# A change to a kernel

A Trainium2 kernel in Tile for eight cores. Each change is traced through the code before it is run; then its result is given, and at the end why.

## The reference

~~~python
import numpy as np
import jax
import jax.numpy as jnp
def _softmax(x, axis=-1):
    return jax.nn.softmax(x, axis=axis)
def _gelu(x):
    return jax.nn.gelu(x, approximate=True)
def _silu(x):
    return jax.nn.silu(x)
def _sigmoid(x):
    return jax.nn.sigmoid(x)
def _layernorm(x, axis=-1, eps=1e-05):
    m = jnp.mean(x, axis=axis, keepdims=True)
    v = jnp.var(x, axis=axis, keepdims=True)
    return (x - m) / jnp.sqrt(v + eps)
def _scatter_add(tgt, idx, src, axis=0):
    return tgt.at[idx].add(src)
def _segment_sum(src, seg, n):
    return jax.ops.segment_sum(src, seg, n)
kernel_name = 'mk_sandwich_d1_jaxref_r4_15874d'
def setup_float32(seed: int=0):
    np.random.seed(seed)
    _w = jnp.asarray
    def _L0_attn_setup():
        import jax, jax.numpy as jnp
        import numpy as np
        import math
        D_MODEL = 1024
        NUM_HEADS = 32
        NUM_KV_HEADS = 8
        HEAD_DIM = D_MODEL // NUM_HEADS
        GROUP = NUM_HEADS // NUM_KV_HEADS
        SEQ_LEN = 512
        BATCH = 2
        ROPE_THETA = 10000.0
        def apply_rope(x, start_pos=0):
            b, h, s, hd = x.shape
            inv_freq = 1.0 / ROPE_THETA ** (jnp.arange(0, hd, 2, dtype=jnp.float32) / hd)
            pos = jnp.arange(start_pos, start_pos + s, dtype=jnp.float32)
            ang = pos[:, None] * inv_freq[None, :]
            cos = jnp.cos(ang).astype(x.dtype)
            sin = jnp.sin(ang).astype(x.dtype)
            xr = x[..., 0::2]
            xi = x[..., 1::2]
            out_r = xr * cos - xi * sin
            out_i = xr * sin + xi * cos
            return jnp.stack([out_r, out_i], axis=-1).reshape(b, h, s, hd)
        key = jax.random.key(0)
        ks = jax.random.split(key, 5)
        qkv_dim = HEAD_DIM * (NUM_HEADS + 2 * NUM_KV_HEADS)
        scale = 1.0 / math.sqrt(D_MODEL)
        return {'x': jax.random.normal(ks[0], (BATCH, SEQ_LEN, D_MODEL), jnp.float32), 'w_qkv': jax.random.normal(ks[1], (qkv_dim, D_MODEL), jnp.float32) * scale, 'b_qkv': jax.random.normal(ks[2], (qkv_dim,), jnp.float32) * 0.01, 'w_o': jax.random.normal(ks[3], (D_MODEL, D_MODEL), jnp.float32) * scale, 'b_o': jax.random.normal(ks[4], (D_MODEL,), jnp.float32) * 0.01}
    _L0_attn_in = _L0_attn_setup()
    def _L0_ffn_setup():
        import jax, jax.numpy as jnp
        import numpy as np
        B, S, D_IN, D_OUT = (2, 512, 1024, 1024)
        E, K, R = (8, 2, 16)
        SCALING = 32.0 / 16.0
        key = jax.random.key(0)
        ks = jax.random.split(key, 6)
        x = jax.random.normal(ks[0], (B, S, D_IN), dtype=jnp.float32)
        gate_w = jax.random.normal(ks[1], (E, D_IN), dtype=jnp.float32) * 0.02
        base_w = jax.random.normal(ks[2], (D_OUT, D_IN), dtype=jnp.float32) * 0.02
        base_b = jax.random.normal(ks[3], (D_OUT,), dtype=jnp.float32) * 0.02
        lora_A = jax.random.normal(ks[4], (E, R, D_IN), dtype=jnp.float32) * 0.02
        lora_B = jax.random.normal(ks[5], (E, D_OUT, R), dtype=jnp.float32) * 0.02
        return {'x': x, 'gate_w': gate_w, 'base_w': base_w, 'base_b': base_b, 'lora_A': lora_A, 'lora_B': lora_B}
    _L0_ffn_in = _L0_ffn_setup()
    _d = {'L0_attn_x': _L0_attn_in['x'], 'L0_attn_w_qkv': _L0_attn_in['w_qkv'], 'L0_attn_b_qkv': _L0_attn_in['b_qkv'], 'L0_attn_w_o': _L0_attn_in['w_o'], 'L0_attn_b_o': _L0_attn_in['b_o'], 'L0_ffn_gate_w': _L0_ffn_in['gate_w'], 'L0_ffn_base_w': _L0_ffn_in['base_w'], 'L0_ffn_base_b': _L0_ffn_in['base_b'], 'L0_ffn_lora_A': _L0_ffn_in['lora_A'], 'L0_ffn_lora_B': _L0_ffn_in['lora_B']}
    _x0 = _d['L0_attn_x']
    _d['L0_attn_x'] = jax.random.normal(jax.random.fold_in(jax.random.key(0), 1), (4, 512, 1024), dtype=_x0.dtype)
    del _x0
    return _d
def reference_float32(L0_attn_x, L0_attn_w_qkv, L0_attn_b_qkv, L0_attn_w_o, L0_attn_b_o, L0_ffn_gate_w, L0_ffn_base_w, L0_ffn_base_b, L0_ffn_lora_A, L0_ffn_lora_B):
    def _L0_attn_ref(x, w_qkv, b_qkv, w_o, b_o):
        import jax, jax.numpy as jnp
        import numpy as np
        import math
        D_MODEL = 1024
        NUM_HEADS = 32
        NUM_KV_HEADS = 8
        HEAD_DIM = D_MODEL // NUM_HEADS
        GROUP = NUM_HEADS // NUM_KV_HEADS
        SEQ_LEN = 512
        BATCH = 2
        ROPE_THETA = 10000.0
        def apply_rope(x, start_pos=0):
            b, h, s, hd = x.shape
            inv_freq = 1.0 / ROPE_THETA ** (jnp.arange(0, hd, 2, dtype=jnp.float32) / hd)
            pos = jnp.arange(start_pos, start_pos + s, dtype=jnp.float32)
            ang = pos[:, None] * inv_freq[None, :]
            cos = jnp.cos(ang).astype(x.dtype)
            sin = jnp.sin(ang).astype(x.dtype)
            xr = x[..., 0::2]
            xi = x[..., 1::2]
            out_r = xr * cos - xi * sin
            out_i = xr * sin + xi * cos
            return jnp.stack([out_r, out_i], axis=-1).reshape(b, h, s, hd)
        bs, seq_len, d_model = x.shape
        qkv = x @ w_qkv.T + b_qkv
        q_dim = NUM_HEADS * HEAD_DIM
        kv_dim = NUM_KV_HEADS * HEAD_DIM
        q, k, v = jnp.split(qkv, [q_dim, q_dim + kv_dim], axis=-1)
        q = q.reshape(bs, seq_len, NUM_HEADS, HEAD_DIM).transpose(0, 2, 1, 3)
        k = k.reshape(bs, seq_len, NUM_KV_HEADS, HEAD_DIM).transpose(0, 2, 1, 3)
        v = v.reshape(bs, seq_len, NUM_KV_HEADS, HEAD_DIM).transpose(0, 2, 1, 3)
        q = apply_rope(q, 0)
        k = apply_rope(k, 0)
        k = jnp.repeat(k, GROUP, axis=1)
        v = jnp.repeat(v, GROUP, axis=1)
        scores = jnp.einsum('bhqd,bhkd->bhqk', q, k) / math.sqrt(HEAD_DIM)
        causal = jnp.tril(jnp.ones((seq_len, seq_len), dtype=bool))
        scores = jnp.where(causal[None, None, :, :], scores, jnp.float32(-1e+20))
        attn = jax.nn.softmax(scores, axis=-1)
        out = jnp.einsum('bhqk,bhkd->bhqd', attn, v)
        out = out.transpose(0, 2, 1, 3).reshape(bs, seq_len, d_model)
        return out @ w_o.T + b_o
    def _L0_ffn_ref(x, gate_w, base_w, base_b, lora_A, lora_B):
        import jax, jax.numpy as jnp
        import numpy as np
        B, S, D_IN, D_OUT = (2, 512, 1024, 1024)
        E, K, R = (8, 2, 16)
        SCALING = 32.0 / 16.0
        gate_logits = jnp.einsum('bsd,ed->bse', x, gate_w)
        weights, selected = jax.lax.top_k(gate_logits, K)
        weights = jax.nn.softmax(weights.astype(jnp.float32), axis=2).astype(x.dtype)
        result = jnp.einsum('bsd,od->bso', x, base_w) + base_b
        w_full = jnp.sum(jax.nn.one_hot(selected, E, dtype=x.dtype) * weights[..., None], axis=2)
        low = jnp.einsum('bsd,erd->ebsr', x, lora_A)
        lora_out = jnp.einsum('ebsr,eor,bse->bso', low, lora_B, w_full)
        result = result + SCALING * lora_out
        return result
    x = L0_attn_x
    x = x + _layernorm(_L0_attn_ref(_layernorm(x, axis=-1), L0_attn_w_qkv, L0_attn_b_qkv, L0_attn_w_o, L0_attn_b_o), axis=-1)
    x = x + _layernorm(_L0_ffn_ref(_layernorm(x, axis=-1), L0_ffn_gate_w, L0_ffn_base_w, L0_ffn_base_b, L0_ffn_lora_A, L0_ffn_lora_B), axis=-1)
    return x
_drawn_inputs = setup_float32
def setup_float32(seed=0):
    import zlib
    import numpy as np
    out = dict(_drawn_inputs(seed))
    spreads = {}
    factors = {'L0_ffn_base_b': 3.351}
    for name, (base, spread) in spreads.items():
        noise = np.random.default_rng([zlib.crc32(name.encode()), seed]).standard_normal(out[name].shape)
        drawn = base * np.exp(spread * noise) if base else spread * noise
        out[name] = jnp.asarray(drawn.astype(out[name].dtype))
    for name, factor in factors.items():
        out[name] = (out[name] * factor).astype(out[name].dtype)
    return out
def setup_inputs():
    return {k: jnp.asarray(v).astype(jnp.bfloat16) for k, v in setup_float32(0).items()}
def reference(**inputs):
    out = reference_float32(**{k: v.astype(jnp.float32) for k, v in inputs.items()})
    return jax.tree.map(lambda v: v.astype(jnp.bfloat16), out)
~~~

## The kernel

This version passes the check below. Parts that the changes do not touch are left out, as marked.

~~~python
import math
from contextlib import ExitStack
import ml_dtypes
import numpy as np
import concourse.bass as bass
import concourse.tile as tile
from concourse import mybir
from concourse.kernels.custom_comms.operand import DstId, remote_transfer
from concourse.libnrt import (
    PhysicalAddress,
    get_dma_mask_from_physical,
    logical_to_physical_core_id,
)
BF = mybir.dt.bfloat16
F32 = mybir.dt.float32
ACT = mybir.ActivationFunctionType
ALU = mybir.AluOpType
AX = mybir.AxisListType
GROUPS = [list(range(8))]
EPS = 1e-5
def input_shard_spec():
    return {
        "L0_attn_x": (("core_a", "core_b"), None, None),
        "L0_attn_w_o": (("core_a", "core_b", "hbm"), None),
        "L0_ffn_base_w": (("core_a", "core_b", "hbm"), None),
        "L0_ffn_lora_A": (("core_a", "core_b", "hbm"), None, None),
        "L0_ffn_lora_B": (None, ("core_a", "core_b", "hbm"), None),
    }
# ... lines 29 to 47 left out
C_ID, C_PERM, C_ONE, C_COS, C_SIN, C_BLK, C_END = np.cumsum(
    [0, 128, 128, 128, 512, 512, 4]
).tolist()
SAFE = 63.0
def kernel(tc, ins, outs):
# ... lines 53 to 72 left out
    ):
# ... lines 74 to 76 left out
        xs = ea.tile([128, 4, 1024], BF, name="xs")
        ct = sb.tile([128, C_END], BF, name="ct")
        wq = ea.tile([128, 6, 1024], BF, name="wq")
        wor = ea.tile([128, 1024], BF, name="wor")
        wbs = ea.tile([128, 1024], BF, name="wbs")
        las = ea.tile([16, 1024], BF, name="las")
        lbs = ea.tile([128, 8, 16], BF, name="lbs")
        gws = ea.tile([8, 1024], BF, name="gws")
        brq = ea.tile([1, 768], BF, name="brq")
        brow = ea.tile([1, 512], BF, name="brow")
        brows = sb.tile([128, 2, 1024], BF, name="brows")
        xo = sb.tile([128, 2, 1024], BF, name="xo")
        def load_x(t, eng):
            eng.dma_start(out=xs[:, t, :], in_=x[0, t * 128 : (t + 1) * 128, :])
        def load_q(g):
            rows = w_qkv[bass.ds(hs_sp * 512, 512), :]
            nc.sync.dma_start(
                out=wq[:, g, :],
                in_=rows.rearrange("(j g d) i -> g j d i", j=4, g=4)[g],
            )
        epst = sb.tile([128, 1], F32, name="epst")
        warm = ea.tile([128, 512], BF, name="warm")
        nc.gpsimd.memset(warm[:], 1.0)
        nc.gpsimd.memset(epst[:], EPS)
        minus = sb.tile([128, 128], BF, name="minus")
# ... lines 102 to 138 left out
        pack_o = ea.tile([128, 1024], BF, name="pack_o")
        pack_f = ea.tile([128, 1280], BF, name="pack_f")
        ag_o = sb.tile([128, 8, 1024], BF, name="ag_o")
        ag_f = sb.tile([128, 8, 1280], BF, name="ag_f")
        xa = sb.tile([128, 4, 256], BF, name="xa")
        senders = (1, 2, 4, 5, 3, 6, 7)
        gath = [
            sb.tile([128, 1024], BF, name=f"gath{t}_{r}")
# ... lines 147 to 159 left out
        s_xa, s_out = cc.sems[2], cc.sems[3:17]
        def mm(o, l, r, start=True, stop=True):
            nc.tensor.matmul(o, l, r, start=start, stop=stop, skip_group_check=True)
        def rsqrt(var, scl, name):
            rs = wk.tile([128, 2], F32, name="rs_" + name)
            nc.scalar.activation(
                out=rs[:, 0:1], in_=var, func=ACT.Ln, bias=epst[:], scale=scl
            )
            nc.scalar.activation(
                out=rs[:, 1:2], in_=rs[:, 0:1], func=ACT.Exp, scale=-0.5
            )
            return rs[:, 1:2]
        def ln_stats(halves, name):
            st = wk.tile([128, 2, 6], F32, name="st_" + name)
            for i, h in enumerate(halves):
                nc.vector.bn_stats(out=st[:, i, :], in_=h)
            mv = wk.tile([128, 2], F32, name="mv_" + name)
            nc.vector.bn_aggr(out=mv[:], in_=st[:].rearrange("p a b -> p (a b)"))
            return mv[:, 0:1], rsqrt(mv[:, 1:2], 1.0, name)
        kf = ea.tile([128, 512], BF, name="kf")
        wos = ea.tile([128, 2, 4, 128], BF, name="wos")
        iota = sb.tile([128, 8], F32, name="iota")
        xT = ea.tile([128, 8, 512], BF, name="xT")
        wqT = [ea.tile([128, 8, 128], BF, name=f"wqT{i}") for i in range(6)]
        vs = ea.tile([128, 4, 4, 33], BF, name="vs")
        bcol = sb.tile([128, 6], F32, name="bcol")
        qk = [ea.tile([128, 512], BF, name=f"qk{g}") for g in range(4)]
        sq = [ea.tile([128, 512], BF, name=f"sq{g}") for g in range(5)]
        cosT, sinT = ct[:, C_COS : C_COS + 512], ct[:, C_SIN : C_SIN + 512]
        def evac(eng, dst, src):
            if eng == "act":
                nc.scalar.copy(out=dst, in_=src)
            else:
                nc.vector.tensor_copy(out=dst, in_=src)
        def turn(src, dst, eng, tag="t"):
            pt = ps.tile(
                [128, 8, 128], BF, name="pt", tag=tag,
                bufs={"t": 2, "big": 3}.get(tag, 1),
            )
            for kt in range(8):
                nc.tensor.transpose(pt[:, kt, :], src(kt), ident)
            evac(eng, dst, pt[:])
        def turn_q(i, eng, tag="t"):
            turn(lambda kt: wq[:, i, kt * 128 : (kt + 1) * 128], wqT[i][:], eng, tag)
        xl, mr = {}, {}
        def stats1(t):
            mr[t] = ln_stats([xs[:, t, 0:512], xs[:, t, 512:1024]], "ln1")
        def half_stats1(t, h):
            if h == 0:
                mr[t] = wk.tile([128, 2, 6], F32, name="st_ln1")
            nc.vector.bn_stats(
                out=mr[t][:, h, :], in_=xs[:, t, h * 512 : (h + 1) * 512]
            )
            if h == 1:
                mv = wk.tile([128, 2], F32, name="mv_ln1")
                nc.vector.bn_aggr(out=mv[:], in_=mr[t][:].rearrange("p a b -> p (a b)"))
                mr[t] = mv[:, 0:1], rsqrt(mv[:, 1:2], 1.0, "ln1")
        def stats1_act(t):
            junk = wk.tile([128, 1024], BF, name="junk", bufs=1)
            acc = wk.tile([128, 3], F32, name="acc")
# ... lines 220 to 229 left out
        def norm1(t, negated=False):
            xl[t] = wk.tile([128, 1024], BF, name="xl")
            nc.vector.tensor_scalar(
                out=xl[t][:], in0=xs[:, t, :], scalar1=mr[t][0], scalar2=mr[t][1],
                op0=ALU.add if negated else ALU.subtract, op1=ALU.mult,
            )
        def turn_x(t, eng, tag="t"):
            turn(
                lambda kt: xl[t][:, kt * 128 : (kt + 1) * 128],
                xT[:, :, t * 128 : (t + 1) * 128], eng, tag,
            )
        def proj_mm(pq, g, h, first):
            hs = slice(h * 256, (h + 1) * 256)
            for kt in range(8):
                mm(pq[:, hs], wqT[g][:, kt, :], xT[:, kt, hs], first and kt == 0, kt == 7)
        def rope_in(pq, g, eng):
            qb = wk.tile([128, 512], BF, name="qb", bufs=3)
            if eng == "act":
                nc.scalar.activation(
                    out=qb[:], in_=pq, func=ACT.Identity, bias=bcol[:, g : g + 1]
                )
            else:
                nc.vector.tensor_scalar(
                    out=qb[:], in0=pq, scalar1=bcol[:, g : g + 1], scalar2=None,
                    op0=ALU.add,
                )
            return qb
        def rope_turn(qb):
            pr = ps.tile([128, 512], F32, name="pr", tag="t")
            mm(pr[:], ct[:, C_PERM : C_PERM + 128], qb[:])
            return pr
        def rope_cos(qb, eng):
            t1 = wk.tile([128, 512], BF, name="t1", bufs=3)
            eng.tensor_mul(out=t1[:], in0=qb[:], in1=cosT)
            return t1
        def rope_sin(pr):
            t2 = wk.tile([128, 512], BF, name="t2", bufs=3)
            nc.vector.tensor_mul(out=t2[:], in0=pr[:], in1=sinT)
            return t2
        def rope_sum(g, t1, t2):
            dst = kf if g == 4 else qk[g]
            nc.vector.tensor_add(out=dst[:], in0=t1[:], in1=t2[:])
        def square(g, qb, eng=nc.gpsimd):
            eng.tensor_mul(out=sq[g][:], in0=qb[:], in1=qb[:])
        wbc = ea.tile([128, 1024], BF, name="wbc")
        def centre():
            st = wk.tile([128, 2, 6], F32, name="st_b")
            for i in range(2):
                nc.vector.bn_stats(out=st[:, i, :], in_=wbs[:, i * 512 : (i + 1) * 512])
            mv = wk.tile([128, 2], F32, name="mv_b")
            nc.vector.bn_aggr(out=mv[:], in_=st[:].rearrange("p a b -> p (a b)"))
            nc.vector.tensor_scalar(
                out=wbc[:], in0=wbs[:], scalar1=mv[:, 0:1], scalar2=None,
                op0=ALU.subtract,
            )
        def big():
            return ps.tile([128, 512], F32, name="pqb", tag="big", bufs=3)[:]
# ... lines 287 to 291 left out
        ):
            hs_pe = nc.tensor.partition_id() % 2
            wz = ps.tile([128, 512], F32, name="wz", tag="t")
            for i in range(7):
                mm(wz[:], warm[:, 0:128], warm[:])
            nc.gpsimd.tensor_copy(
                out=brow[:].rearrange("p (g j d) -> p g j d", j=4, g=4),
                in_=brq[:, 0:512].rearrange("p (j g d) -> p g j d", j=4, g=4),
            )
            nc.gpsimd.memset(vs[:, :, :, 32], 1.0)
            nc.gpsimd.iota(
                iota[:], pattern=[[1, 8]], base=0, channel_multiplier=0,
                allow_small_or_imprecise_dtypes=True,
            )
            def idle(n):
                wz = ps.tile([128, 512], F32, name="wz", tag="t")
                for i in range(n):
                    mm(wz[:], warm[:, 0:128], warm[:])
            one = stats1_act(1)
            next(one)
            stats1(0)
            next(one, None)
            half_stats1(2, 0)
            norm1(0)
            half_stats1(2, 1)
            turn_x(0, "act")
            half_stats1(3, 0)
            norm1(1, True)
            half_stats1(3, 1)
            norm1(2)
            norm1(3)
            turn_q(4, "dve", "o0")
            turn_x(1, "act")
            turn_x(2, "act", "big")
            turn_q(0, "act", "o1")
            turn_x(3, "dve", "u")
            pb = ps.tile([128, 6], F32, name="pb", tag="t")
            one1 = ct[0:1, C_ONE : C_ONE + 1]
            pqk, pq0 = big(), [big(), big()]
            proj_mm(pqk, 4, 0, True)
            for g in range(4):
                mm(pb[:, g : g + 1], brow[:, g * 128 : (g + 1) * 128], one1)
            for i in range(2):
                mm(pb[:, 4 + i : 5 + i], brq[:, 512 + 128 * i : 640 + 128 * i], one1)
            nc.vector.tensor_copy(out=bcol[:], in_=pb[:])
            proj_mm(pqk, 4, 1, False)
            qbk = rope_in(pqk, 4, "act")
            t1k = rope_cos(qbk, nc.gpsimd)
            half = [slice(h * 256, (h + 1) * 256) for h in range(2)]
            qb0, t1q, t2q = (
                wk.tile([128, 512], BF, name=n, bufs=3) for n in ("qb", "t1", "t2")
            )
            def rope_half(h):
                nc.scalar.activation(
                    out=qb0[:, half[h]], in_=pq0[h][:, half[h]], func=ACT.Identity,
                    bias=bcol[:, 0:1],
                )
                yield
                nc.vector.tensor_mul(
                    out=t1q[:, half[h]], in0=qb0[:, half[h]], in1=cosT[:, half[h]]
                )
                pr = ps.tile([128, 512], F32, name="pr", tag="t")
                mm(pr[:, 0:256], ct[:, C_PERM : C_PERM + 128], qb0[:, half[h]])
                nc.vector.tensor_mul(
                    out=t2q[:, half[h]], in0=pr[:, 0:256], in1=sinT[:, half[h]]
                )
                nc.vector.tensor_add(
                    out=qk[0][:, half[h]], in0=t1q[:, half[h]], in1=t2q[:, half[h]]
                )
            proj_mm(pq0[0], 0, 0, True)
            prk = rope_turn(qbk)
            proj_mm(pq0[1], 0, 1, True)
            t2k = rope_sin(prk)
            ropes = [rope_half(h) for h in range(2)]
            for r in (0, 0, 1):
                next(ropes[r], None)
            turn_q(5, "act", "o0")
            rope_sum(4, t1k, t2k)
            next(ropes[1], None)
            square(4, qbk)
            square(0, qb0)
            turn_q(1, "act", "o1")
            turn_q(2, "dve", "u")
            turn_q(3, "dve")
            centre()
        def project(g, n):
            pq = ps.tile([128, 512], F32, name="pq", tag="u", bufs=1)
            for kt in range(8):
                mm(pq[:], wqT[g][:, kt, :], xT[:, kt, :], kt == 0, kt == 7)
                if kt % n == n - 1 and kt < 7:
                    yield
            qb = rope_in(pq[:], g, "act")
            yield
            t1 = rope_cos(qb, nc.vector)
            yield
            yield
            rope_sum(g, t1, rope_sin(rope_turn(qb)))
            square(g, qb, nc.vector)
        def packs():
            for a in range(2):
                nc.gpsimd.tensor_copy(
                    out=wos[:, a, :, :].rearrange("p g (j d) -> p g j d", j=4),
                    in_=wor[:, a * 512 : (a + 1) * 512].rearrange(
                        "p (j g d) -> p g j d", j=4, g=4
                    ),
                )
            turn(
                lambda i: wos[:, i // 4, i % 4, :],
                pack_o[:].rearrange("p (a b) -> p a b", a=8), "dve",
            )
            cc.remote_dma_broadcast_einops(
                ag_o[:], pack_o[:], remote_sem=s_ago, repeat="R p f -> S p R f"
            )
            yield
            yield
            turn(
                lambda kt: wbc[:, kt * 128 : (kt + 1) * 128],
                pack_f[:, 0:1024].rearrange("p (a b) -> p a b", a=8), "dve",
            )
            yield
            yield
            pt = ps.tile([128, 8, 128], BF, name="pt", tag="t")
            for kt in range(8):
                nc.tensor.transpose(
                    pt[:, 0, kt * 16 : (kt + 1) * 16],
                    las[:, kt * 128 : (kt + 1) * 128], ident[0:16, 0:16],
                )
                nc.tensor.transpose(
                    pt[:, 2, kt * 8 : (kt + 1) * 8],
                    gws[:, kt * 128 : (kt + 1) * 128], ident[0:8, 0:8],
                )
            nc.tensor.transpose(pt[:, 1, :], lbs[:].rearrange("p e r -> p (e r)"), ident)
            nc.vector.tensor_copy(
                out=pack_f[:, 1024:1280], in_=pt[:, 0:2, :].rearrange("p a b -> p (a b)")
            )
            nc.vector.tensor_copy(
                out=gT[:].rearrange("p a b -> p (a b)"), in_=pt[:, 2, 0:64]
            )
            cc.remote_dma_broadcast_einops(
                ag_f[:], pack_f[:], remote_sem=s_agf, repeat="R p f -> S p R f"
            )
            cc.wait_inc(s_ago, 16, acquire=[ag_o[:]])
            cc.wait_inc(s_agf, 16, acquire=[ag_f[:]])
        gT = sb.tile([128, 8, 8], BF, name="gT")
        nsum = sb.tile([128, 136], F32, name="nsum")
        aT = ea.tile([128, 2, 4, 256], BF, name="aT")
        def row_max(q, mT, mpad, cs):
            m32 = wk.tile([128, 4, 4], F32, name="m32", bufs=1)
            for qt in range(4):
                w = (qt + 1) * 128
                for j in range(4):
                    s = ps.tile([128, 512], F32, name="s", tag="t")
                    rows = slice(32 * j, 32 * j + 32)
                    mm(s[:, 0:w], q[rows, qt * 128 : w], kf[rows, 0:w])
                    junk = wk.tile([128, 512], BF, name="junk", bufs=1)
                    nc.vector.tensor_tensor_reduce(
                        out=junk[:, 0:w], in0=s[:, 0:w], in1=cs[:, 512 - w : 512],
                        scale=1.0, scalar=-3e38, op0=ALU.add, op1=ALU.max,
                        accum_out=m32[:, qt, j : j + 1],
                    )
            nc.gpsimd.tensor_copy(
                out=mpad[:].rearrange("p q (j r) -> p q j r", j=4)[:, :, :, 0],
                in_=m32[:],
            )
            pm = ps.tile([128, 512], BF, name="pm", tag="t")
            for qt in range(4):
                nc.tensor.transpose(
                    pm[:, qt * 128 : (qt + 1) * 128], mpad[:, qt, :], ident
                )
            nc.vector.tensor_copy(out=mT[:], in_=pm[:])
        def tiles_of(kts):
            return [(kt, 0 if kt < 3 else 256, kt * 128) for kt in kts]
        def scores(q, kts, j, mT=None, cs=None):
            rows = slice(32 * j, 32 * j + 32)
            pT = wk.tile([128, 512], BF, name="pT", bufs=8)
            if mT is None:
                st = ps.tile([128, 512], F32, name="st", tag="big", bufs=3)
            else:
                st = ps.tile([128, 512], F32, name="s1", tag="t")
            for kt, c0, q0 in tiles_of(kts):
                dst = st[:, c0 : c0 + 512 - q0]
                mm(dst, kf[rows, q0 : q0 + 128], q[rows, q0:512], True, mT is None)
                if mT is not None:
                    mm(
                        dst, cs[rows, 512 + 128 * j : 640 + 128 * j],
                        mT[rows, q0:512], False, True,
                    )
            w = 384 if len(kts) == 2 else 512 - q0
            nc.scalar.activation(
                out=pT[:, 0:w], in_=st[:, 0:w], func=ACT.Exp, scale=scale
            )
            n = len(kts)
            diag = pT[:].rearrange("p (a b) -> p a b", a=2)[:, 0:n, 0:128]
            nc.gpsimd.affine_select(
                out=diag, in_=diag, pattern=[[0, n], [1, 128]],
                compare_op=ALU.is_ge, fill=0.0, base=0, channel_multiplier=-1,
            )
            return pT
        def new_po():
            po = [ps.tile([128, 512], F32, name="po", tag=f"o{h}", bufs=1) for h in range(2)]
            return [t[:, 0:264].rearrange("p (t j e) -> p t j e", t=2, j=4) for t in po]
        def weigh(po, kts, j, pT):
            for kt, c0, q0 in tiles_of(kts):
                for qt in range(kt, 4):
                    c = c0 + qt * 128 - q0
                    mm(
                        po[qt // 2][:, qt % 2, j, 0:33], pT[:, c : c + 128],
                        vs[:, kt, j, :],
                        kt == 0 and j == 0 and qt % 2 == 0, kt == qt,
                    )
        def normalise(po, h):
            rz = wk.tile([128, 2, 4], F32, name="rz")
            am = wk.tile([128, 2, 4, 32], BF, name="am")
            nc.vector.reciprocal(out=rz[:], in_=po[h][:, :, :, 32])
            nc.vector.tensor_mul(
                out=am[:], in0=po[h][:, :, :, 0:32],
                in1=rz[:].unsqueeze(3).to_broadcast([128, 2, 4, 32]),
            )
            return am
        def flip(dst, am):
            pa = ps.tile([128, 2, 128], BF, name="pa", tag="t")
            for i in range(2):
                nc.tensor.transpose(
                    pa[:, i, :], am[:, i, :, :].rearrange("p j d -> p (j d)"), ident
                )
            nc.vector.tensor_scalar(
                out=dst, in0=pa[:].rearrange("p a b -> p (a b)"),
                scalar1=bcol[:, 5:6], scalar2=None, op0=ALU.add,
            )
        def check_norms():
            pn = ps.tile([128, 5, 4, 4], F32, name="pn", tag="u", bufs=1)
            for g in range(5):
                for t in range(4):
                    mm(
                        pn[:, g, t, :], sq[g][:, t * 128 : (t + 1) * 128],
                        ct[:, C_BLK : C_BLK + 4],
                    )
                yield
            n2 = sb.tile([128, 2], BF, name="n2")
            nc.vector.tensor_reduce(
                out=n2[:, 0:1], in_=pn[:, 0:4, :, :].rearrange("p a b c -> p (a b c)"),
                axis=AX.X, op=ALU.max,
            )
            nc.vector.tensor_reduce(
                out=n2[:, 1:2], in_=pn[:, 4, :, :].rearrange("p b c -> p (b c)"),
                axis=AX.X, op=ALU.max,
            )
            yield
            yield
            yield
            pn2 = ps.tile([1, 2, 128], BF, name="pn2", tag="t")
            for i in range(2):
                nc.tensor.transpose(pn2[:, i, :], n2[:, i : i + 1], ident)
            nm = sb.tile([1, 2], F32, name="nm")
            nc.vector.tensor_reduce(out=nm[:], in_=pn2[:], axis=AX.X, op=ALU.max)
            bound = sb.tile([1, 1], F32, name="bound")
            nc.vector.tensor_mul(out=bound[:], in0=nm[:, 0:1], in1=nm[:, 1:2])
            nc.vector.tensor_scalar(
                out=flag[:], in0=bound[:], scalar1=(SAFE / scale) ** 2, scalar2=None,
                op0=ALU.is_gt,
            )
        flag = sb.tile([1, 1], mybir.dt.int32, name="flag")
        def halves(tag):
            if tag == "o":
                return [
                    ps.tile([128, 512], F32, name="pbo", tag=f"o{n}", bufs=1)[:]
                    for n in range(2)
                ]
            return [
                ps.tile([128, 512], F32, name="pbig", tag="big", bufs=3)[:]
                for n in range(2)
            ]
        def wo_bias(py):
            for n in range(2):
                mm(py[n], ident, brows[:, 0, n * 512 : (n + 1) * 512], True, False)
        def wo_part(py, lhs, half, g, last, ns):
            for n in ns:
                mm(
                    py[n].rearrange("p (r o) -> p r o", r=4), lhs,
                    ag_o[:, 4 * n : 4 * n + 4, bass.ds((half * 4 + g) * 128, 128)],
                    False, last,
                )
        def wo_own(py, t, g):
            wo_part(
                py,
                aT[:, bass.ds(hs_pe, 1), g, t * 128 : (t + 1) * 128].rearrange(
                    "p a b -> p (a b)"
                ),
                hs_pe, g, False, (0, 1),
            )
        def wo_other(py, t, g, n):
            wo_part(py, xa[:, g, t * 128 : (t + 1) * 128], 1 - hs_pe, g, g == 3, (n,))
        key_tiles = ((0,), (1,), (2, 3))
        steps = [(g, kts, j) for g in range(4) for kts in key_tiles for j in range(4)]
        def chain(*gens):
            for g in gens:
                yield from g
                yield
        extra = chain(
            project(1, 2), project(2, 2), packs(), project(3, 2), check_norms()
        )
        with tc.manual_schedule(
            engines={mybir.EngineType.PE, mybir.EngineType.DVE}
        ):
            pTs, pos, flips = {}, {}, []
            def step_scores(i):
                g, kts, j = steps[i]
                return scores(qk[g][:], kts, j)
            ahead, per_g = 2, len(steps) // 4
            lags = {}
            for i in range(len(steps)):
                lags.setdefault(i + max(1, 3 - i % per_g // 2), []).append(i)
            for i in range(ahead):
                pTs[i] = step_scores(i)
            pv = ps.tile([128, 4, 128], F32, name="pv", tag="o0", bufs=1)
            for t in range(4):
                for kt in range(8):
                    mm(
                        pv[:, t, :], xT[:, kt, t * 128 : (t + 1) * 128],
                        wqT[5][:, kt, :], t == 0 and kt == 0, kt == 7,
                    )
            nc.vector.tensor_copy(
                out=vs[:, :, :, 0:32], in_=pv[:].rearrange("p t (j d) -> p t j d", j=4)
            )
            def weigh_step(i):
                g, kts, j = steps[i]
                if g not in pos:
                    pos[g] = new_po()
                weigh(pos[g], kts, j, pTs.pop(i))
                if j == 3 and kts[0]:
                    h = kts[0] - 1
                    flips.append((i + 5, aT[:, h, g, :], normalise(pos[g], h)))
            for i in range(len(steps)):
                for k in (i + ahead, i + ahead + 1):
                    if i % 2 == 0 and k < len(steps):
                        pTs[k] = step_scores(k)
                if i == len(steps) - 2:
                    unsafe = nc.values_load(flag[:], min_val=0, max_val=1)
                for s in lags.pop(i, ()):
                    weigh_step(s)
                next(extra, None)
                while flips and flips[0][0] <= i:
                    flip(*flips.pop(0)[1:])
            for _ in extra:
                pass
            assert len(flips) == 1
            flip(*flips.pop()[1:])
            py0 = halves("big")
            wo_bias(py0)
            weigh_step(len(steps) - 1)
            assert not pTs and len(flips) == 1
            early_g = (0, 1, 2)
            wo_own(py0, 0, 0)
            pn = ps.tile([128, 136], F32, name="pn", tag="t")
            def column_sums(kts):
                for kt in kts:
                    mm(pn[:, 128:136], minus[:], gT[:, kt, :], kt == 0, kt == 7)
                    mm(
                        pn[:, 0:128].rearrange("p (e r) -> p e r", e=8), minus[:],
                        ag_f[:, :, 1024 + kt * 16 : 1024 + kt * 16 + 16], False, kt == 7,
                    )
            column_sums(range(2))
            flip(*flips[0][1:])
            column_sums(range(2, 8))
            nc.vector.tensor_copy(out=nsum[:], in_=pn[:])
            wo_own(py0, 0, 1)
            wo_own(py0, 0, 2)
        with tc.If(unsafe > 0):
            cs = ea.tile([128, 1024], BF, name="cs")
            nc.sync.dma_start(out=cs[:], in_=ctab[:, C_END:])
            mT = ea.tile([128, 512], BF, name="mT")
            mpad = ea.tile([128, 4, 128], BF, name="mpad")
            nc.gpsimd.memset(mpad[:], 0.0)
            qg = ea.tile([128, 512], BF, name="qg")
            ag = ea.tile([128, 2, 256], BF, name="ag")
            qa = ea.tile([128, 4, 512], BF, name="qa")
            for g in range(4):
                nc.vector.tensor_copy(out=qa[:, g, :], in_=qk[g][:])
            with tc.For_i(0, 4, 1) as g:
                nc.vector.tensor_copy(
                    out=qg[:], in_=qa[:, bass.ds(g, 1), :].rearrange("p a b -> p (a b)")
                )
                row_max(qg, mT, mpad, cs)
                po = new_po()
                for kts in key_tiles:
                    for j in range(4):
                        weigh(po, kts, j, scores(qg, kts, j, mT, cs))
                for h in range(2):
                    flip(ag[:, h, :], normalise(po, h))
                nc.vector.tensor_copy(
                    out=aT[:, :, bass.ds(g, 1), :].rearrange("p h a b -> p h (a b)"),
                    in_=ag[:],
                )
            wo_bias(py0)
            for g in early_g:
                wo_own(py0, 0, g)
        for arm in tc.SwitchCoreId([mybir.EngineType.Pool], n=128):
            rank = arm.logical % 8
            base = arm.logical - rank
            dst = logical_to_physical_core_id(
                base + (rank ^ 1), arm.node_id_4, trn_type="TRN2"
            )
            pa = PhysicalAddress.from_phys(dst)
            free = get_dma_mask_from_physical(arm.pa.phys, dst)
            engines = [e for e in range(16) if free >> e & 1]
            cc.remote_dma_fused(
                [
                    remote_transfer(
                        dst_ids=[DstId(rid=pa.rid, pnc=pa.pnc)],
                        dma_engine_mask=sum(1 << e for e in engines[8 * i : 8 * i + 8]),
                        remote_sem=s_xa.sem,
                        src=aT[:, ~rank & 1, 2 * i : 2 * i + 2, :].rearrange(
                            "p a b -> p (a b)"
                        ),
                        dst=xa[:, 2 * i : 2 * i + 2, :].rearrange("p a b -> p (a b)"),
                    )
                    for i in range(2)
                ]
            )
        cc.wait_inc(s_xa, 16, acquire=[xa[:]])
        def store(ob, t):
            cols = [slice(n * 512, (n + 1) * 512) for n in range(2)]
            for arm in tc.SwitchCoreId(
                [mybir.EngineType.Pool, mybir.EngineType.SP], n=128
            ):
                rank = arm.logical % 8
                phys = [
                    logical_to_physical_core_id(
                        arm.logical - rank + r, arm.node_id_4, trn_type="TRN2"
                    )
                    for r in range(8)
                ]
                masks = [get_dma_mask_from_physical(p, phys[0]) for p in phys]
                if rank:
                    pa = PhysicalAddress.from_phys(phys[0])
                    k = len(senders) * t + senders.index(rank)
                    for n in (1, 0) if rank in (1, 2, 4) else (0, 1):
                        cc.remote_dma_fused(
                            [
                                remote_transfer(
                                    dst_ids=[DstId(rid=pa.rid, pnc=pa.pnc)],
                                    dma_engine_mask=masks[rank],
                                    remote_sem=s_out[k].sem,
                                    src=ob[n][:],
                                    dst=gath[k][:, cols[n]],
                                )
                            ]
                        )
                else:
                    for n in (1, 0):
                        nc.sync.dma_start(
                            out=of[t * 128 : (t + 1) * 128, cols[n]], in_=ob[n][:]
                        )
                    for i, r in enumerate(senders):
                        k = len(senders) * t + i
                        cc.wait_inc(
                            s_out[k], 2 * bin(masks[r]).count("1"), acquire=[gath[k][:]]
                        )
                        row = r * 256 + t * 128
                        nc.sync.dma_start(out=of[row : row + 128, :], in_=gath[k][:])
        pys = [py0, None]
        c = [{}, {}]
        def rstd_of(var, bias, name):
            rs = wk.tile([128, 2], F32, name="rs_" + name)
            nc.scalar.activation(out=rs[:, 0:1], in_=var, func=ACT.Ln, bias=bias)
            nc.scalar.activation(
                out=rs[:, 1:2], in_=rs[:, 0:1], func=ACT.Exp, scale=-0.5
            )
            return rs
        def stats(parts, name):
            st = wk.tile([128, 2, 6], F32, name="st_" + name)
            for i, h in enumerate(parts):
                nc.vector.bn_stats(out=st[:, i, :], in_=h)
            mv = wk.tile([128, 2], F32, name="mv_" + name)
            nc.vector.bn_aggr(out=mv[:], in_=st[:].rearrange("p a b -> p (a b)"))
            return mv
        def stats_y(t):
            c[t]["mv1"] = stats(pys[t], "lny")
            c[t]["rs1"] = rstd_of(c[t]["mv1"][:, 1:2], epst[:], "lny")
        def residual(t, n):
            if n == 0:
                c[t]["x1"] = wk.tile([128, 1024], BF, name="x1")
            ns = slice(n * 512, (n + 1) * 512)
            if t or n:
                yb = wk.tile([128, 512], BF, name="yb")
                nc.scalar.mul(out=yb[:], in_=pys[t][n], mul=c[t]["rs1"][:, 1:2])
                nc.vector.tensor_add(out=c[t]["x1"][:, ns], in0=yb[:], in1=xo[:, t, ns])
            else:
                nc.vector.scalar_tensor_tensor(
                    out=c[t]["x1"][:, ns], in0=pys[t][n], scalar=c[t]["rs1"][:, 1:2],
                    in1=xo[:, t, ns], op0=ALU.mult, op1=ALU.add,
                )
        def shifted(t):
            x1p = c[t]["x1p"] = wk.tile([128, 1024], BF, name="x1p")
            nc.gpsimd.tensor_scalar(
                out=x1p[:], in0=c[t]["x1"][:], scalar1=c[t]["ps1"][:], scalar2=None,
                op0=ALU.add,
            )
        def turn_x1(t, ns=(0, 1)):
            if 0 in ns:
                c[t]["x2T"] = [
                    wk.tile([128, 4, 128], BF, name=f"x2T{n}") for n in range(2)
                ]
            x2T = c[t]["x2T"]
            for n in ns:
                pt = ps.tile([128, 4, 128], BF, name="pt", tag="t")
                for i in range(4):
                    kt = 4 * n + i
                    nc.tensor.transpose(
                        pt[:, i, :], c[t]["x1"][:, kt * 128 : (kt + 1) * 128], ident
                    )
                nc.scalar.copy(out=x2T[n][:], in_=pt[:])
        def x2(t, kt):
            return c[t]["x2T"][kt // 4][:, kt % 4, :]
        def small(shape, dt, name):
            return ps.tile(shape, dt, name=name, tag="t")
        def small_mm(t):
            pl = c[t]["pl"] = small([128, 136], F32, "pl")
            for kt in range(8):
                mm(pl[:, 128:136], x2(t, kt), gT[:, kt, :], kt == 0, kt == 7)
                mm(
                    pl[:, 0:128].rearrange("p (e r) -> p e r", e=8), x2(t, kt),
                    ag_f[:, :, 1024 + kt * 16 : 1024 + kt * 16 + 16], False, kt == 7,
                )
        def stats_x(t):
            x1 = c[t]["x1"]
            mv = c[t]["mv2"] = stats([x1[:, 0:512], x1[:, 512:1024]], "ln2")
            rs = c[t]["rs2"] = rstd_of(mv[:, 1:2], epst[:], "ln2")
            sd = wk.tile([128, 1], F32, name="sd")
            nc.scalar.activation(out=sd[:], in_=rs[:, 0:1], func=ACT.Exp, scale=0.5)
            dg = c[t]["dg"] = wk.tile([128, 128], BF, name="dg")
            nc.scalar.mul(out=dg[:], in_=ident, mul=sd[:])
            e2 = c[t]["e2"] = wk.tile([128, 1], F32, name="e2")
            nc.vector.tensor_scalar(
                out=e2[:], in0=mv[:, 1:2], scalar1=EPS, scalar2=EPS,
                op0=ALU.add, op1=ALU.mult,
            )
            ps1 = c[t]["ps1"] = wk.tile([128, 1], F32, name="ps1")
            nc.vector.tensor_scalar(
# ... lines 831 to 833 left out
        def route(t):
            pc = wk.tile([128, 136], F32, name="pc")
            nc.vector.scalar_tensor_tensor(
                out=pc[:], in0=nsum[:], scalar=c[t]["mv2"][:, 0:1], in1=c[t]["pl"][:],
                op0=ALU.mult, op1=ALU.add,
            )
            lg = pc[:, 128:136]
            mx = wk.tile([128, 8], F32, name="mx")
            nc.vector.max(out=mx[:], in_=lg)
            c[t]["route"] = pc, mx
        def weights(t):
            pc, mx = c[t]["route"]
            lg = pc[:, 128:136]
            gsc = wk.tile([128, 4], F32, name="gsc")
# ... lines 848 to 852 left out
            ix = wk.tile([128, 8], mybir.dt.uint32, name="ix")
            nc.vector.max_index(out=ix[:], in_max=mx[:], in_values=lg)
            ixf = wk.tile([128, 2], F32, name="ixf")
            nc.vector.tensor_copy(out=ixf[:], in_=ix[:, 0:2])
            c[t]["route"] = pc, gsc, ixf
        def mix(t):
# ... lines 859 to 863 left out
            wf = wk.tile([128, 2, 8], F32, name="wf")
# ... lines 865 to 873 left out
            hs = c[t]["hs"] = wk.tile([128, 8, 16], BF, name="hs")
# ... lines 875 to 880 left out
        def base_mm(t, n, kts=range(8)):
            if "pf" not in c[t]:
                c[t]["pf"] = halves("o") if t else [
                    ps.tile([128, 512], F32, name="pf", tag=tag, bufs=bufs)[:]
# ... lines 885 to 888 left out
            for kt in kts:
                mm(
                    o3, x2(t, kt),
                    ag_f[:, 4 * n : 4 * n + 4, kt * 128 : (kt + 1) * 128], kt == 0, False,
                )
        def turn_h(t):
            ph = small([128, 128], BF, "ph")
            nc.tensor.transpose(ph[:], c[t]["hs"][:].rearrange("p e r -> p (e r)"), ident)
            hT = c[t]["hT"] = wk.tile([128, 128], BF, name="hT")
            nc.scalar.copy(out=hT[:], in_=ph[:])
        def bias_mm(t, n):
            mm(
                c[t]["pf"][n], c[t]["dg"][:],
                brows[:, 1, n * 512 : (n + 1) * 512], False, False,
            )
        def lora_mm(t, n):
            mm(
                c[t]["pf"][n].rearrange("p (r o) -> p r o", r=4), c[t]["hT"][:],
                ag_f[:, 4 * n : 4 * n + 4, 1152:1280], False, True,
            )
        def stats_f(t):
            mv = stats(c[t]["pf"], "lnf")
            rs = c[t]["rsf"] = rstd_of(mv[:, 1:2], c[t]["e2"][:], "lnf")
            c[t]["mvf"] = mv
            if t:
                pc1 = c[t]["pc1"] = wk.tile([128, 512], BF, name="pc1")
                nc.vector.tensor_scalar(
                    out=pc1[:], in0=c[t]["pf"][1], scalar1=mv[:, 0:1], scalar2=None,
                    op0=ALU.subtract,
                )
        def last(t):
            pf, x1p, rs, mv = (c[t][i] for i in ("pf", "x1p", "rsf", "mvf"))
            on = wk.tile([128, 2, 512], BF, name="on")
            ob = [wk.tile([128, 512], BF, name=f"ob{n}") for n in range(2)]
            k = wk.tile([128, 1], F32, name="k")
# ... lines 924 to 931 left out
            if t:
# ... lines 933 to 935 left out
                )
            else:
                nc.vector.scalar_tensor_tensor(
                    out=on[:, 1, :], in0=pf[1], scalar=rs[:, 1:2],
# ... lines 940 to 1016 left out
~~~

## The check

Each version is built for the chip and then run in the instruction-level simulator with its race detector on. The run must end, and the outputs must be finite and agree with the reference within bounds. A version can fail by a data race, a semaphore race, a deadlock, NaN or inf, wrong values, a read of memory that it has not written, or a refusal by the build. The simulator fills memory that was never written with NaN and refuses most reads of bytes that still belong to an earlier tile. Tile gives a tile its slot at its first write; tiles of one tag take their slots in the order in which the code first writes them, while other ready work may be reordered; a deadlock over slots is found when the kernel is built.

## Change 1, to the kernel above

~~~diff
--- before.py
+++ after.py
@@ -489,7 +489,12 @@
             return pT
         def new_po():
             po = [ps.tile([128, 512], F32, name="po", tag=f"o{h}", bufs=1) for h in range(2)]
+            spare.append(po[1][:, 264:512])
             return [t[:, 0:264].rearrange("p (t j e) -> p t j e", t=2, j=4) for t in po]
+        spare = []
+        def busy_pe(n):
+            for _ in range(n if spare else 0):
+                mm(spare[-1], warm[:, 0:128], warm[:, 0:248], False)
         def weigh(po, kts, j, pT):
             for kt, c0, q0 in tiles_of(kts):
                 for qt in range(kt, 4):
@@ -620,6 +625,8 @@
                 weigh(pos[g], kts, j, pTs.pop(i))
                 if j == 3 and kts[0]:
                     h = kts[0] - 1
+                    if h:
+                        spare.clear()
                     flips.append((i + 5, aT[:, h, g, :], normalise(pos[g], h)))
             for i in range(len(steps)):
                 for k in (i + ahead, i + ahead + 1):
@@ -627,6 +634,7 @@
                         pTs[k] = step_scores(k)
                 if i == len(steps) - 2:
                     unsafe = nc.values_load(flag[:], min_val=0, max_val=1)
+                busy_pe(2 if i >= 24 else 1)
                 for s in lags.pop(i, ()):
                     weigh_step(s)
                 next(extra, None)
~~~

### Trace

1. The diff, in order.
   - `new_po` appends `po[1][:, 264:512]` (tag `o1`, one bank, fp32) to a list.
   - `spare = []` and `busy_pe(n)` are new. `busy_pe` issues `mm(spare[-1], warm[:, 0:128], warm[:, 0:248], False)`, so start=False, stop=True.
   - `weigh_step` clears the list at h=1, before `normalise`.
   - The main loop calls `busy_pe` once per trip, or twice from i=24, before the weigh steps.

2. Operands. `warm` is a [128, 512] bf16 tile. The stationary operand is [128, 128], the moving operand [128, 248], and the output [128, 248] fp32. Columns 264 to 511 are bytes 1056 to 2047, which ends exactly at the 2 KiB bank edge. One bank, 248 ≤ 512 columns, PSUM destination, SBUF sources: legal. The product is 128 everywhere.

3. Who writes `warm`? `nc.gpsimd.memset(warm[:], 1.0)` fills all 512 columns long before, and the `wz` matmuls already read it. It lives in `ea`, which also holds `qk` and `aT`. Both are used in or after this loop, so the pool is still open. No printed line rewrites `warm` or takes another tile of that name.

4. When is the list non-empty? `lags` sends step i to trip i + max(1, 3 - (i%12)//2). Steps 0, 1, 2 go to trips 3, 4, 4; step 11 to 12; step 12 to 15; step 23 to 24; step 24 to 27; step 35 to 36; step 36 to 39; step 47 to 48, which is after the loop.
   - Trips 0 to 3: empty when `busy_pe` runs, because `new_po` runs later in trip 3.
   - Trips 4 to 12: filled, one matmul each. Step 11 clears it later in trip 12.
   - Trips 13 to 15: empty. Trips 16 to 24: filled, with two matmuls in trip 24.
   - Trips 25 to 27: empty. Trips 28 to 36: filled, two each.
   - Trips 37 to 39: empty. Trips 40 to 47: filled, then cleared by `weigh_step(len(steps) - 1)`.

5. Could a filler be the first write of a `po[1]` tile, taking the slot before the real work or leaving old bits? The first weigh of each group is kt=0, j=0, and its loop reaches qt=2 with `kt == 0 and j == 0 and qt % 2 == 0` true. That matmul has start=True into `po[1]` and comes in the same trip as `new_po`, before any filler. PE is under `manual_schedule`, and the fillers follow in code order. The slot is taken by the weigh.

6. Could a filler spoil the sums? The Trainium skill's PSUM page says a first_mm matmul clears the bits of the whole 2 KiB bank on the quadrants written, and that a matmul without it adds where a bit is set and overwrites where it is clear. The qt=2 matmul writes 128 partitions, so every bit of the bank is cleared. The first filler then overwrites columns 264 to 511, and later ones add 128. Being start=False, a filler clears nothing, and it sets bits only on its own columns. The sums sit in columns 0 to 263 (2×4×33 = 264). No overlap and no stale bytes read; at most 18 fillers per group reach 2304, finite and never read.

7. Could a filler meet a DVE read of the same bank? `normalise(pos[g], 0)` reads `po[0]`, tag `o0`: another bank. `normalise(pos[g], 1)` reads the `o1` bank. It is issued in `weigh_step` for j=3, kts=(2, 3), after `spare.clear()`. So all fillers of that group precede it in program order, and none follows until the next `new_po`. The tracker serialises same-bank pairs within the tensor, so the DVE read waits on the fillers as it does on the weighs. The Trainium skill states that matmuls start and complete in program order, so a wait on the later weigh also covers the fillers.

8. Neighbours on PE. `step_scores` uses 32-row tiles into the `big` banks, while a filler uses the full array into `o1`. The skill's collision between row tiles needs one shared bank, and the writers of `po[1]` (weigh and filler) both have K=128. No row-tile pair shares it.

9. Could slots form a cycle? A filler needs only `warm` and an `o1` tile already held. The next group's first write, step 12 in trip 15, needs the release after `normalise` from trip 12. That `normalise` waits on PE work issued earlier, fillers included. No filler names a released tile, since the list is cleared before the last reader. No cycle appears.

10. The `If` arm calls `new_po` and appends once, but no `busy_pe` follows, so the entry is inert. `spare` is bound before the first call of `new_po`. Later users of `o1`, such as `halves("o")`, come after the last reader. The bodies of `base_mm` and `last` are partly left out and are not touched.

11. Weighing. The riskiest access is the start=False filler in a bank shared with live sums and read by DVE. It is closed by the start=True matmul at qt=2 and by `spare.clear()` before `normalise`. No fault was found; a pass is expected.

Verdict before the run: it passes the check (chance of passing: 93 in 100).

### Result

The version passed the check.

## Why change 1 passed

A near version gave wrong values:

~~~text
AssertionError: relative error 5.635585e-01 > 2e-2
assert 0.5635584844024067 < 0.02
~~~

From that version to this one:

~~~diff
--- before.py
+++ after.py
@@ -495,5 +495,5 @@
         def busy_pe(n):
             for _ in range(n if spare else 0):
-                mm(spare[-1], warm[:, 0:128], warm[:, 0:248])
+                mm(spare[-1], warm[:, 0:128], warm[:, 0:248], False)
         def weigh(po, kts, j, pT):
             for kt, c0, q0 in tiles_of(kts):
~~~

The version holds because a filler does no more than use idle columns of a live bank. `po[1]` carries the running sums in columns 0 to 263, and `busy_pe` writes columns 264 to 511 of the same 2 KiB bank, between weigh steps.

The easiest place to break is the start flag. The Trainium skill's PSUM page gives the deciding rule: a first_mm matmul clears the written-bits of the whole bank on the quadrants it writes, and a later matmul without it overwrites where the bit is clear. In `mm(spare[-1], warm[:, 0:128], warm[:, 0:248], False)` the last argument is start, so a filler clears no bits.

The near version left it out, so `start=True` from `mm` applied. From trip 4 on, each filler wiped the bits of the live sums. A weigh for a later key tile then replaced its partial sum, the denominator column 32 included, instead of adding. Rows of query tiles 2 and 3 lost earlier keys, which is finite and fits `relative error 5.635585e-01 > 2e-2`. The message names no tile; the one differing line pins it.

`spare.clear()` also ends a group's fillers before `normalise` reads the bank at h=1. A version without that line was not run.

The trace in hindsight. Step 6 decided it: the qt=2 start matmul leaves columns 264 to 511 clear, and a filler with start=False clears nothing. The near version's wrong values confirm that this flag carries the result.

Step 1 is false in "calls `busy_pe` once per trip, or twice from i=24": `busy_pe(2 if i >= 24 else 1)` is one call per trip whose argument becomes 2. Step 4's counts are unaffected. Recounted, the groups hold 9, 10, 18 and 16 fillers, so the most is 18, and 18 × 128 = 2304 stands.

The pass settles step 9's doubt about a slot cycle and step 7's about the DVE read in the simulator. Step 3 on `warm` and step 10 on the later users of `o1` could speak only for the printed lines; the pass shows no fault from the left-out ones.

To carry over. When a matmul is added into unused columns of a PSUM bank that holds an open accumulation, check its start flag as well as its columns, because on trn2 start clears the written-bits of the whole bank on the quadrants written.
